# A change to a kernel

A Trainium2 kernel in raw Bass. Each change is traced through the code before it is run; then its result is given, and at the end why.

## The inputs

From the reference program:

~~~python
kernel_name = 'mk_gnn_preln_d4_gnn_r32_0d3510'
~~~

The reference program's inputs, by name, type and shape:

~~~text
x: float32 [3125, 128]
src: int32 [103125]
dst: int32 [103125]
edge_attr_16: float32 [103125, 16]
edge_weight: float32 [103125]
L0_gnn_W: float32 [128, 128]
L0_gnn_b: float32 [128]
L1_gnn_Wq: float32 [4, 128, 32]
L1_gnn_Wk: float32 [4, 128, 32]
L1_gnn_Wv: float32 [4, 128, 32]
L2_gnn_W_self: float32 [2, 128, 128]
L2_gnn_b_self: float32 [2, 128]
L2_gnn_W_neigh: float32 [2, 128, 128]
L2_gnn_b_neigh: float32 [2, 128]
L2_gnn_layer_bias: float32 [2, 128]
L2_gnn_W_agg: float32 [128, 128]
L2_gnn_b_agg: float32 [128]
L3_gnn_W: float32 [128, 128]
L3_gnn_edge_w: float32 [16, 128]
L3_gnn_b: float32 [128]
~~~

## The kernel

This version passes the check below. Parts that the changes do not touch are left out, as marked.

~~~python
from contextlib import ExitStack
from itertools import count
import concourse.bass as bass
from concourse import mybir
from concourse.alu_op_type import AluOpType as ALU
F32 = mybir.dt.float32
BF16 = mybir.dt.bfloat16
I32 = mybir.dt.int32
ACT = mybir.ActivationFunctionType
AX = mybir.AxisListType
N = 3125
E = 103125
D = 128
P = 125
TILES = N // P
WIN = 5
WINDOWS = N // WIN
WPT = P // WIN
# ... lines 19 to 33 left out
HEADS, HID = 4, 32
# ... lines 35 to 40 left out
COLS = 20
# ... lines 42 to 64 left out
def chained(eng, sem, start=0):
    done = [start]
    def link(ins):
        done[0] += 1
        ins.then_inc(sem, 1)
        eng.wait_ge(sem, done[0])
# ... lines 71 to 78 left out
def start_rows(eng, out, in_, done):
    eng.dma_start(out[0:EVEN], in_[0:EVEN]).then_inc(done, 16)
    eng.dma_start(out[EVEN:P], in_[EVEN:P]).then_inc(done, 16)
# ... lines 82 to 89 left out
def layer_norm(nc, dve, link, X, norm, var_ready, std_ready, inv_ready):
    stats, mv, rstd, lift = norm
    for s, (a, b) in enumerate(NORM_PARTS):
# ... lines 93 to 102 left out
def scale_rows(nc, act, X, H, norm, var_ready, std_ready, inv_ready, h_ready):
    stats, mv, rstd, lift = norm
    for s, (a, b) in enumerate(NORM_PARTS):
# ... lines 106 to 113 left out
def window_starts(nc, T, starts, X, ident, ones, iota, iota_tile, irregular, sort):
    JOINT, PIECES = 4, 9
    WIDE = TILES + 1
    PADDED = (CHUNKS + JOINT - 1) // JOINT * JOINT
    SIDE = JOINT * WIDE
    assert PADDED % (JOINT * PIECES) == 0 and WPT == TILES
    used = []
    with ExitStack() as c:
# ... lines 122 to 142 left out
        before = e(nc.sbuf_tensor(unique("before"), [TILES, TILES], F32))
        pairs = e(nc.sbuf_tensor(unique("pairs"), [SIDE, SIDE], F32))
# ... lines 145 to 147 left out
        first = e(nc.sbuf_tensor(unique("first"), [TILES, WPT], F32))
# ... lines 149 to 176 left out
        def vector(dve):
# ... lines 178 to 188 left out
            blocks = ident[0:SIDE, 0:SIDE].rearrange("p (j h) -> p j h", h=WIDE)
            link(nc.vector.tensor_reduce(fold[:], blocks.rearrange("p j h -> p h j"), axis=AX.X, op=ALU.add))
            link(nc.vector.tensor_reduce(same[:], blocks, axis=AX.X, op=ALU.add))
# ... lines 192 to 224 left out
            link(nc.vector.tensor_tensor(first[:], upto[:], hist[:], ALU.subtract))
            link(nc.vector.tensor_scalar(first[:], first[:], off_ps[:, 0:1], float(E - SEEN), ALU.add, ALU.min))
            link(nc.vector.tensor_copy(first_i[:], first[:]))
            marks["starts"] = count[0]
            link(nc.vector.tensor_scalar(end[:], upto[:], off_ps[:, 0:1], None, ALU.add))
            link(nc.vector.scalar_tensor_tensor(over[:], first[:], 1.0, end[:], ALU.mult, ALU.subtract))
# ... lines 231 to 237 left out
        def _(pe):
# ... lines 239 to 252 left out
            for k, n in enumerate((P, EGROUPS // EG, TILES)):
# ... lines 254 to 256 left out
        def _(sp):
# ... lines 258 to 260 left out
            with nc.allow_non_contiguous_dma(reason="an edge a row, and two of every edge group"):
# ... lines 262 to 265 left out
            with nc.allow_non_contiguous_dma(reason="runs of twenty edges, and one destination of every block"):
# ... lines 267 to 299 left out
def place_batches(nc, T, pool, sort, slots, first, end):
    fetch_batch(nc, T, sort, first)
    for b in range(first, end):
# ... lines 303 to 311 left out
def fetch_weights(sp, T, W, raw, parts, raw_in, rest_in):
    sources = (T["L0_gnn_W"], T["L2_gnn_W_self"][0], T["L2_gnn_W_self"][1], T["L2_gnn_W_neigh"][0],
               T["L2_gnn_W_neigh"][1], T["L2_gnn_W_agg"])
    for k, w in enumerate(sources):
        sp.dma_start(raw[:, k, :], w).then_inc(raw_in, 16)
    for k, name in enumerate(("Wq", "Wk", "Wv")):
# ... lines 318 to 321 left out
    for k, b in enumerate(rows):
        sp.dma_start(parts[0:1, 2 * k:2 * k + 2, :], b.rearrange("(o l) d -> o l d", o=1)).then_inc(rest_in, 16)
    for k, name in enumerate(("L0_gnn_b", "L2_gnn_b_agg", "L3_gnn_b")):
# ... lines 325 to 328 left out
        ins = nc.tensor.transpose(flipped[:, k // 4, (k % 4) * D:(k % 4 + 1) * D], raw[:, k, :], ident[:])
    ins.then_inc(turned, 1)
def keep_weights(nc, dve, W, parts, flipped, rest_in, turned, moved):
    dve.wait_ge(turned, 1)
    for k, name in enumerate(TURNED):
# ... lines 334 to 338 left out
def edge_slots(nc, T, W, starts, X, H, norm, ident, keys, w_parts, w_last16, w_last, steps, gathered, ones, irregular, sort, slots,
# ... lines 340 to 342 left out
    with ExitStack() as c:
# ... lines 344 to 346 left out
        rows = e(nc.sbuf_tensor(unique("rows"), [P, BLOCKS, KINDS - 1, SEEN], I32))
# ... lines 348 to 376 left out
        HALF = COLS // 2
# ... lines 378 to 384 left out
        nothing = e(nc.sbuf_tensor(unique("nothing"), [FULL, LISTS * SLOT], F32))
# ... lines 386 to 416 left out
        def _(pool):
# ... lines 418 to 433 left out
            for b in range(BLOCKS):
                for k, name in enumerate(("src", "dst", "edge_weight")):
# ... lines 436 to 441 left out
        def _(dve):
# ... lines 443 to 457 left out
            for b in range(SORT_BLOCKS):
                for k in range(2):
                    first, n = k * HALF, COLS - k * HALF
                    ins = nc.vector.tensor_tensor(alike[k][:, b].rearrange("p d (c e) -> p d c e", e=2),
                                                  list_of2[:, b, first:first + HALF].unsqueeze(2).broadcast_to([P, HALF, n // 2, 2]),
                                                  list_of[:, b, first:].rearrange("p (c e) -> p c e", e=2).unsqueeze(1)
# ... lines 464 to 553 left out
        def _(act):
            scale_rows(nc, act, X, H, norm, var_ready, std_ready, inv_ready, h_ready)
            for b in range(BLOCKS):
                for h in range(2):
                    act.wait_ge(turn_done, 2 * b + h + 1)
                    for k, out in enumerate((src_f, dst_in, weight)):
                        out = out[:].rearrange("p (w h) -> p h w", h=2)[:, h, b * P:(b + 1) * P]
                        nc.scalar.copy(out, turned[:, h, k * P:(k + 1) * P]).then_inc(copied, 1)
# ... lines 562 to 564 left out
            for k in range(2):
                if k:
                    act.wait_ge(rest_ready, 1)
                nc.scalar.copy(w_last16[:, :, k], tenth).then_inc(rounded, 1)
                nc.scalar.copy(w_parts[:, :, k], twice).then_inc(rounded, 1)
    return used
def adjacency(nc, T, counts, logs, weightsT, ident, keys, w_parts, w_last, steps, out_degree, in_parts, sort, slots, used_before):
    G = 2 * GRP
    ROUNDS = (TILES + 3) // 4
    after = [[0, 1], [2, 3], [4], [5], [6]]
# ... lines 575 to 579 left out
    with ExitStack() as c:
# ... lines 581 to 596 left out
        weighed = sem("pairs_weighed")
# ... lines 598 to 613 left out
        def known(t):
            return isinstance(t, int)
        def has(t):
            return not known(t) or t >= 0
# ... lines 618 to 642 left out
        def _(dve):
# ... lines 644 to 651 left out
            def tile(t, u):
                for q in range(NGRP):
                    b = (NGRP * u + q) % 2
                    if has(t - 1):
# ... lines 656 to 659 left out
                    if has(t - 1) or q >= 2:
# ... lines 661 to 663 left out
                    nc.vector.tensor_tensor(pair_weight[:, b, :, 0:WEIGHED].rearrange("p k g (a e) -> p k g a e", e=2),
                                            pair.unsqueeze(1).broadcast_to([P, 3, WEIGHED, FULL // 2, 2]),
                                            twice(w_parts, 3, WEIGHED, t, q).rearrange("p (k g) a e -> p k g a e", k=3),
                                            ALU.mult).then_inc(weighed, 1)
                    for back, p in DROPS[q]:
                        if has(t - back):
# ... lines 670 to 678 left out
        def _(pe):
# ... lines 680 to 695 left out
            def tile(t, u):
                for q in range(NGRP):
# ... lines 698 to 704 left out
                    pe.wait_ge(weighed, t * NGRP + (q + 1))
# ... lines 706 to 713 left out
                    if q == 0 and has(t - 2):
                        ins = sum_degrees(t - 2, u, b)
                    ins.then_inc(grouped, 1)
                    if has(t - 1):
# ... lines 718 to 725 left out
        def _(act):
# ... lines 727 to 729 left out
            def keep_degrees(t, b):
                nc.scalar.copy(row_of(degree_parts, t), built[b][0:P, SPARE:SPARE + TILES]).then_inc(summed, 1)
            def copy_round(t, u, r):
# ... lines 733 to 740 left out
                for p, (first, end) in enumerate(PIECES):
                    if r == first and has(t - 2):
                        act.wait_ge(log_stored[p][u], (t - u) * 16)
                nc.scalar.activation(log[:, u, here], flipped[0:P, b, 0:n], ACT.Ln, bias=tiny[:]).then_inc(straight, 1)
            def scale_last_pair(t, u, q):
                b = (NGRP * u + q) % 2
                act.wait_ge(made, t * NGRP + (q + 1))
                if has(t - 1) or q >= 2:
# ... lines 749 to 752 left out
            def tile(t, u):
                scale_last_pair(t, u, 0)
                act.wait_ge(free, t + 1)
                for q in range(NGRP):
# ... lines 757 to 762 left out
                    for c, out in enumerate((cT, wT)):
                        o = out[:, u, 0:N].rearrange("p (a w k) -> p w a k", w=WPT, k=WIN)[:, q * GRP:(q + 1) * GRP]
                        if c == 0 and q == 0 and has(t - 2):
                            keep_degrees(t - 2, b)
                        nc.scalar.copy(o, seen[:, :, c]).then_inc(copied, 1)
                    if has(t - 1):
# ... lines 769 to 777 left out
        def _(sp):
# ... lines 779 to 796 left out
            def tile(t, u):
                if has(t - 2):
                    turned_landed(t - 2, u)
                if has(t - 1):
                    landed(t - 1, 1 - u)
                for back, p in order:
                    if has(t - back):
# ... lines 804 to 806 left out
                if has(t - 1):
# ... lines 808 to 813 left out
            for p, (first, end) in enumerate(PIECES):
# ... lines 815 to 823 left out
def general_adjacency(nc, T, counts, logs, weightsT, iota, iota_tile, out_degree, in_parts):
# ... lines 825 to 827 left out
    with ExitStack() as c:
# ... lines 829 to 863 left out
        with nc.Fori(0, TILES) as t:
            with nc.Fori(0, TILES) as a:
                with nc.Block() as block:
# ... lines 867 to 899 left out
                    def _(pe):
                        def step(k, first=False, last=False):
                            pe.wait_ge(made, k * 2 + 4)
                            for j in range(STEP):
                                edge = dict(start=first and j == 0, stop=last and j == STEP - 1)
# ... lines 905 to 907 left out
                        step(0, first=True)
# ... lines 909 to 917 left out
                    def _(sp):
                        sp.wait_ge(copied, 1)
                        sp.wait_ge(logged, 2)
                        with nc.allow_non_contiguous_dma(reason="a block of a wider array"):
                            for k, out in enumerate((logs, weightsT, counts)):
# ... lines 923 to 947 left out
def move_tiles(nc, act, XT, flipped, turned, moved, before):
    for r, a0, n in quads():
        act.wait_ge(turned, before + r + 1)
        nc.scalar.copy(XT[:, a0 * P:(a0 + n) * P], flipped[:, r % 2, 0:n * P]).then_inc(moved, 1)
def gcn_layer(nc, T, counts, X, H, W, ones, out_degree, sort, slots, used_before):
    BUFS = 5
    own = []
    with ExitStack() as c:
# ... lines 956 to 987 left out
        def _(act):
# ... lines 989 to 991 left out
            for k in range(7):
                n = min(512, N - 512 * k)
                if k % 2:
                    nc.scalar.copy(aggT[:, 512 * k:512 * k + n], agg[:, k, 0:n]).then_inc(agg_moved, 1)
# ... lines 996 to 1021 left out
        def _(pe):
            pe.sem_inc(used, BUFS)
            nc.tensor.matmul(last[:, 0:D], ones[0:1, 0:P], W["bias"][0:1, 0, :], start=True, stop=True).then_inc(bias_done, 1)
            def turn(i, first=False, last_turn=False):
                for u in range(BUFS):
                    pe.wait_ge(scaled_done, i * BUFS + (u + 1))
                    pe.wait_ge(loaded[u], i * 32 + 32)
                    for k in range(7):
                        n = min(512, N - 512 * k)
                        ins = nc.tensor.matmul(agg[:, k, 0:n], scaled[:, u, :], block_in[:, u, 512 * k:512 * k + n],
                                               start=(first and u == 0), stop=(last_turn and u == BUFS - 1))
                    ins.then_inc(used, 1)
            turn(0, first=True)
# ... lines 1035 to 1046 left out
def regular_gcn_layer(nc, T, counts, X, H, W, ones, out_degree, sort, slots, used_before):
    BUFS = 5
    own = []
    with ExitStack() as c:
# ... lines 1051 to 1085 left out
        def _(act):
# ... lines 1087 to 1089 left out
            for k in range(7):
                n = min(512, N - 512 * k)
                if k % 2:
                    nc.scalar.copy(aggT[:, 512 * k:512 * k + n], agg[:, k, 0:n]).then_inc(agg_moved, 1)
# ... lines 1094 to 1127 left out
        def _(pe):
            pe.sem_inc(used, BUFS)
            nc.tensor.matmul(last[:, 0:D], ones[0:1, 0:P], W["bias"][0:1, 0, :], start=True, stop=True).then_inc(bias_done, 1)
            def turn(i, first=False, last_turn=False):
                for u in range(BUFS):
                    pe.wait_ge(scaled_done, i * (5 * BUFS) + 5 * (u + 1))
                    pe.wait_ge(loaded[u], i * 32 + 32)
                    for j in range(3):
                        for k in range(7):
                            n = min(512, N - 512 * k)
                            ins = nc.tensor.matmul(agg[:, k, 0:n], parts[:, u, j, :], block_in[:, u, 512 * k:512 * k + n],
                                                   start=(first and u == 0 and j == 0),
                                                   stop=(last_turn and u == BUFS - 1 and j == 2))
                    ins.then_inc(used, 1)
            turn(0, first=True)
# ... lines 1143 to 1202 left out
def project(nc, HT, W, QT, keysT, V):
# ... lines 1204 to 1207 left out
    with ExitStack() as c:
# ... lines 1209 to 1242 left out
        def _(act):
# ... lines 1244 to 1246 left out
            for r, a0, m in quads():
                if r % 2:
                    act.wait_ge(v_ready, r + 1)
                    act.wait_ge(v_moved, r)
                    nc.scalar.copy(V[:, a0:a0 + m, :].rearrange("p a d -> p (a d)"), out[0:P, 2 + r % 2, 0:m * D]).then_inc(v_moved, 1)
# ... lines 1252 to 1267 left out
def fetch_last_layer(nc, T, sp, last):
    with nc.allow_non_contiguous_dma(reason="runs of five edges, and one destination of every group"):
# ... lines 1270 to 1275 left out
    for half in range(2):
        for k in range(2):
            at = half * SECOND_ROWS + k * SLOT
            sp.dma_start(last["quad_mix"][at:at + EDIM, k, :], T["L3_gnn_edge_w"]).then_inc(last["in"], 16)
LAST_LOADS = 3 + EG + 4 + 1
def attention(nc, T, logs, keysT, X, H, QT, V, ident, last):
    PW = 4 * P
    PIECE = 2 * PW
    PAIR = 2 * HID
    GROUPS = len(quads())
    LAST = GROUPS - 1
    PIECES = [(p, PIECE * p, min(PIECE, N - PIECE * p)) for p in range((N + PIECE - 1) // PIECE)]
    TAIL = PIECES[-1][2]
# ... lines 1289 to 1297 stand in the diff
    with ExitStack() as c:
        e = c.enter_context
        sem = recorded_semaphores(nc, e, used)
        log_in = e(nc.sbuf_tensor(unique("log_in"), [P, N], F32))
        key = e(nc.sbuf_tensor(unique("key"), [D, 2, 2, P], F32))
        extra = e(nc.sbuf_tensor(unique("score"), [P, 2 * HEADS - 1, N], F32))
        rows = [H[:].rearrange("p t d -> p (t d)")[:, 0:N]] + [extra[:, k] for k in range(2 * HEADS - 1)]
        score = [rows[HEADS * u:HEADS * (u + 1)] for u in range(2)]
        one_by_one = {(0, 0)}
        def both_heads(u, first):
            k = HEADS * u + first - 1
            return extra[:, k:k + 2]
        rise = e(nc.sbuf_tensor(unique("rise"), [P, 2, 2 * PIECE], F32))
        weighed = e(nc.sbuf_tensor(unique("weighed"), [P, RING, HEADS, P], F32))
        peaks = e(nc.sbuf_tensor(unique("peaks"), [P, 2, HEADS, 2, len(PIECES)], F32))
        tiny = e(nc.sbuf_tensor(unique("tiny"), [P, 1], F32))
        shift = e(nc.sbuf_tensor(unique("shift"), [P, 2, HEADS], F32))
        total = e(nc.sbuf_tensor(unique("total"), [P, 2, HEADS], F32))
        share = e(nc.sbuf_tensor(unique("share"), [P, HEADS], F32))
        mixed_copy = e(nc.sbuf_tensor(unique("mixed_copy"), [D, P], F32))
        raw = e(nc.psum_tensor(unique("raw"), [P, HEADS, 512], F32))
# ... lines 1319 to 1325 stand in the diff
        tensor_go = sem("tensor_go")
        scored = sem("scored")
        risen = sem("risen")
        summed = sem("logs_added")
        added = sem("rise_added")
        shifted = sem("shifted")
        steepened = sem("peaks_steepened")
        tiny_made = sem("tiny_made")
        totalled = sem("totals_kept_positive")
        exped = sem("exped")
        turned = sem("probs_turned")
        moved_act = sem("moved_by_act")
        moved_dve = sem("moved_by_dve")
        valued = sem("values_summed")
        mix_copied = sem("mix_copied")
        mix_turned = sem("mix_turned")
        norm_steps = sem("norm_steps")
        finished = sem("finished")
        block = e(nc.Block())
        def known(t):
# ... lines 1346 to 1357 stand in the diff
            with eng.Fori(1, TILES // 2) as i:
                body(i * 2, 0)
                body(i * 2 + 1, 1)
            body(TILES - 1, 0)
            body(TILES, 1)
            body(TILES + 1, 0)
        def wait_moved(eng, t, a):
            if a in BY_ACT:
                eng.wait_ge(moved_act, t * len(BY_ACT) + by_act[a + 1])
            else:
                eng.wait_ge(moved_dve, t * (TILES - len(BY_ACT)) + by_dve[a + 1])
        def wait_slot(eng, t, a):
            if a >= RING:
                eng.wait_ge(valued, t * TILES + (a - RING + 1))
            elif not (known(t) and t == 0):
                before = TILES - 1 if a == 0 else TILES - 1 - RING + a
                eng.wait_ge(valued, t * TILES + (before + 1 - TILES))
        @block.sync
        def _(sp):
# ... lines 1377 to 1390 left out
            with nc.allow_non_contiguous_dma(reason="a part of a wider row"):
# ... lines 1392 to 1395 left out
                def tile(t, u):
                    next_logs(t)
                    sp.wait_ge(scored, t * GROUPS + GROUPS)
# ... lines 1399 to 1406 left out
        def _(pe):
            def score_group(t, u, g):
                if g == 0:
                    pe.wait_ge(key_loaded[u], (t - u) * 32 + 64)
                if not (known(t) and t == 0 and g == 0):
                    pe.wait_ge(risen, t * (2 * GROUPS) + 2 * g)
                    pe.wait_ge(summed, t * SUMS + 2 * g)
                pe.sem_inc(tensor_go, 1)
                if g < LAST:
                    for i in range(2):
                        for j in range(2):
                            part = slice(j * PAIR + i * HID, j * PAIR + (i + 1) * HID)
                            ins = nc.tensor.matmul(raw[:, 2 * i + j, 0:PW], key[part, u, g % 2, :], QT[part, PW * g:PW * (g + 1)],
                                                   start=True, stop=True)
                else:
                    for h in range(HEADS):
# ... lines 1423 to 1468 stand in the diff
        def _(act):
# ... lines 1470 to 1479 stand in the diff
                                         raw[:, 2 * half:2 * half + 2, 0:n], ACT.Relu, scale=1.0 / SLOPE - 1.0).then_inc(risen, 1)
            def exp_head(t, u, k):
                h = (2, 3, 0, 1)[k]
                act.wait_ge(added, t * (2 * GROUPS) + (2 * (GROUPS - 1) + k // 2 + 1))
                if k == 0:
                    act.wait_ge(shifted, t + 1)
                    if not (known(t) and t == 0):
                        act.wait_ge(finished, t * 1)
                nc.scalar.activation(score[u][h], score[u][h], ACT.Exp, bias=shift[:, u, h:h + 1],
                                     accum_out=total[:, u, h:h + 1]).then_inc(exped, 1)
            def steepen(t, u):
                act.wait_ge(summed, t * SUMS + SUMS)
                nc.scalar.activation(peaks[:, u, :, 1, :], peaks[:, u, :, 0, :], ACT.Copy, scale=1.0 / SLOPE).then_inc(steepened, 1)
            def keep_positive(t, u):
                act.wait_ge(exped, t * HEADS + HEADS)
                nc.scalar.activation(total[:, u, :], total[:, u, :], ACT.Relu, bias=tiny[:]).then_inc(totalled, 1)
# ... lines 1496 to 1502 stand in the diff
                nc.scalar.copy(mixed_copy[:], mixedT).then_inc(mix_copied, 1)
            def tile(t, u):
                for g in range(GROUPS):
                    if has(t):
# ... lines 1507 to 1525 stand in the diff
        def _(dve):
            def add_logs(t, u, g):
                p, at, w = PIECES[g // 2]
                dve.wait_ge(scored, t * GROUPS + (g + 1))
                dve.wait_ge(log_loaded[p], t * 32 + 32)
                if not (known(t) and t < 2):
                    dve.wait_ge(turned, t * TILES + (min(8 * p + 8, TILES) - 2 * TILES))
                dve.sem_inc(vector_go, 1)
                order = (1, 0) if g < LAST else (2, 3, 0, 1)
                for k in order:
                    if k == 0:
                        dve.wait_ge(risen, t * (2 * GROUPS) + (2 * g + 1))
                        dve.sem_inc(vector_go, 1)
                    if g < LAST:
                        h = 2 * (g % 2) + k
                        halves = lambda x: x[:, at:at + w].rearrange("p (j n) -> p j n", j=2)
                        seen = raw[:, 2 * k:2 * k + 2, 0:PW]
                    else:
                        h = k
                        halves = lambda x: x[:, at:at + w]
                        seen = raw[:, h, 0:w]
                    nc.vector.tensor_tensor_reduce(out=halves(score[u][h]), in0=seen, in1=halves(log_in[:]), scale=1.0, scalar=FLOOR,
                                                   op0=ALU.add, op1=ALU.max, accum_out=peaks[:, u, h, 0, p:p + 1]).then_inc(summed, 1)
            def find_shift(t, u):
                dve.wait_ge(steepened, t + 1)
                if not (known(t) and t < 2):
                    dve.wait_ge(exped, t * HEADS - HEADS)
                nc.vector.tensor_reduce(shift[:, u, :], peaks[:, u].rearrange("p h s n -> p h (s n)"), axis=AX.X, op=ALU.max,
                                        negate=True).then_inc(shifted, 1)
# ... lines 1555 to 1561 stand in the diff
                dve.wait_ge(norm_steps, t + 1)
                dve.wait_ge(mix_turned, t + 2)
                own = row_of(X, t) if not known(t) else X[:, t, :]
                for h in range(HEADS):
                    head = slice(h * HID, (h + 1) * HID)
                    ins = nc.vector.scalar_tensor_tensor(own[:, head], mixed[:, head], share[:, h:h + 1], own[:, head], ALU.mult, ALU.add)
# ... lines 1568 to 1582 stand in the diff
            dve.sem_inc(finished, 1)
            all_tiles(dve, tile)
        @block.gpsimd
        def _(pool):
            def tile(t, u):
                for g in range(GROUPS):
# ... lines 1589 to 1596 stand in the diff
                            h = 2 * (g % 2) + 1 - k
                            nc.gpsimd.tensor_tensor(score[u][h][:, here], score[u][h][:, here],
                                                    rise[:, b, PIECE * (1 - k):PIECE * (2 - k)], ALU.add).then_inc(added, 1)
                            continue
                        pool.wait_ge(summed, t * SUMS + (2 * g + 2 * k + 2))
                        risen_pair = rise[:, b, TAIL * first:TAIL * (first + 2)].rearrange("p (k n) -> p k n", k=2)
                        if (u, first) in one_by_one:
                            nc.gpsimd.tensor_tensor(score[u][first][:, here], score[u][first][:, here], risen_pair[:, 0], ALU.add)
                            nc.gpsimd.tensor_tensor(score[u][first + 1][:, here], score[u][first + 1][:, here], risen_pair[:, 1],
                                                    ALU.add).then_inc(added, 1)
                        else:
                            pair = both_heads(u, first)[:, :, here]
                            nc.gpsimd.tensor_tensor(pair, pair, risen_pair, ALU.add).then_inc(added, 1)
# ... lines 1610 to 1630 left out
def fetch_weight_slice(sp, weightsT, ring, loaded, chunk, first, n):
# ... lines 1632 to 1634 left out
    start_rows(sp, ring[:, slot, 0:n, :], weightsT[first:first + n, :, cols].rearrange("t p c -> p t c"), loaded[slot])
def weighted_layers(nc, T, weightsT, ring, loaded, X, H, HT, Z, W, ones, per_node, ident, sort, slots):
# ... lines 1637 to 1639 left out
    half = len(order[0])
# ... lines 1641 to 1643 left out
    for G, (step, t0, n) in enumerate(groups):
        mine = [(step, t, min(2, t0 + n - t)) for t in range(t0, t0 + n, 2)]
        pairs_of.append(range(len(pairs), len(pairs) + len(mine)))
        pairs += mine
    pairs_in_step = len(pairs) // 2
    place = [{t: k for k, (s, t, m) in enumerate(pairs) if s == step} for step in range(2)]
    with ExitStack() as c:
# ... lines 1651 to 1654 left out
        mixed = e(nc.sbuf_tensor(unique("mixed"), [P, 2, D], F32))
# ... lines 1656 to 1671 left out
        added = e(nc.semaphore(unique("rows_added")))
# ... lines 1673 to 1677 left out
        def _(sp):
            with nc.allow_non_contiguous_dma(reason="some columns of some tiles"):
                for G, (step, t0, n) in enumerate(groups):
                    if G < 2 or step == 1 and G - half < kept:
# ... lines 1682 to 1687 left out
        def _(act):
            for k, (step, t, m) in enumerate(pairs):
                act.wait_ge(turned, k + 1)
                nc.scalar.copy(HT[:, t * P:(t + m) * P], flipped[:, k % 2, 0:m * P]).then_inc(moved, 1)
        @block.vector
        def _(dve):
            link = chained(dve, row_steps)
            def total_group(G):
                step, t0, n = groups[G]
                dve.wait_ge(chunk_used, per * (G + 1))
                if step:
                    dve.wait_ge(moved, max(place[0][t] for t in range(t0, t0 + n, 2)) + 1)
                nc.vector.tensor_tensor(total[:, G % 2, 0:n * P], agg[:, G % 2, 0:n * P], HT[:, t0 * P:(t0 + n) * P],
                                        ALU.add).then_inc(totalled, 1)
            def make_rows(k):
# ... lines 1703 to 1707 left out
                for i in range(m):
                    ins = nc.vector.scalar_tensor_tensor(mixed[:, i, :], lin[:, k % 2, i, 0:D], per_node[:, t + i:t + i + 1],
                                                         self_part[:, i, :], ALU.mult, ALU.add)
                link(ins)
                nc.vector.scalar_tensor_tensor(into[:, t:t + m, :], mixed[:, 0:m, :], SLOPE, mixed[:, 0:m, :], ALU.mult,
                                               ALU.max).then_inc(rows_done, 1)
            def add_output(k):
                step, t, m = pairs[k]
                dve.wait_ge(multiplied, k - pairs_in_step + 1)
                nc.vector.tensor_tensor(X[:, t:t + m, :], X[:, t:t + m, :], out[:, 0:m, :], ALU.add).then_inc(added, 1)
# ... lines 1718 to 1730 left out
        def _(pe):
            for i, at in enumerate((3, 4, 1)):
                ins = nc.tensor.matmul(bias_ps[:, i, :], ones[0:1, 0:P], W["bias"][0:1, at, :], start=True, stop=True)
            ins.then_inc(bias_done, 1)
            def sum_slice(G, j):
# ... lines 1736 to 1741 left out
                if not (step and G - half < kept):
                    before = sum(1 for x in range(slot, chunk + 1, SLOTS2) if not half * per <= x < (half + kept) * per)
                    pe.wait_ge(loaded[slot], 32 * before)
                if step and G == half:
                    last = max(k for k, (s, t, m) in enumerate(pairs[:pairs_in_step])
# ... lines 1747 to 1777 left out
            def multiply_output(G):
                for k in pairs_of[G]:
                    step, t, m = pairs[k]
                    pe.wait_ge(moved, k + 1)
                    if k > pairs_in_step:
                        pe.wait_ge(added, k - pairs_in_step)
# ... lines 1784 to 1787 left out
            for G in range(len(groups) + 1):
                for j in range(per):
                    if G < len(groups):
                        sum_slice(G, j)
                    if G:
                        if j == 0:
                            apply_weights(G - 1)
                        elif j == 2:
                            turn_rows(G - 1)
                        elif j == 3 and groups[G - 1][0]:
                            multiply_output(G - 1)
def general_edges(nc, T, src_i, dst_i, dst_rel, attr, attrT, mix, index, gathered, message, acc, bias, ident,
                  iota, iota_tile, projected):
    with ExitStack() as c:
# ... lines 1802 to 1816 left out
        with nc.Fori(0, TILES) as t:
            with nc.Block() as block:
# ... lines 1819 to 1834 left out
                def _(pe):
                    pe.sem_inc(reduced, 1)
                    def group(g, first=False, last=False):
# ... lines 1838 to 1846 left out
                        for k in range(EG):
                            ins = nc.tensor.matmul(sums[:], message[:, 0, k, :], hot[:, k, :], start=first and k == 0,
                                                   stop=last and k == EG - 1)
                        ins.then_inc(reduced, 1)
                    group(0, first=True)
# ... lines 1852 to 1877 left out
def edge_layer(nc, T, X, HT, W, ones, ident, iota, iota_tile, irregular, projected, block_base, slots, last):
# ... lines 1879 to 1892 left out
    with ExitStack() as c:
        e = c.enter_context
        rows = e(nc.sbuf_tensor(unique("xw_rows"), [P, TILES, D], F32))
# ... lines 1896 to 1914 left out
        def load_block(sp, b):
            u = b % BLOCK_BUFFERS
            by_half = slots[b].rearrange("r (j l x) w -> r j l (x w)", l=2, x=2)
            for half in range(2):
                at = half * SECOND_ROWS
                sp.dma_start(pay[:, u, :, at:at + 2 * SLOT], by_half[:, :, half, :]).then_inc(slots_in[u], 16)
# ... lines 1921 to 1927 left out
        with ExitStack() as c1:
# ... lines 1929 to 1950 left out
            def _(pool):
# ... lines 1952 to 1958 left out
                for half in range(2):
                    nc.gpsimd.affine_select(out=ramp[:, 2 * half:2 * half + 2], in_=ramp[:, 2 * half:2 * half + 2],
                                            compare_op=ALU.not_equal, fill=1.0, base=-EDIM - half * SECOND_ROWS,
# ... lines 1962 to 2001 left out
            def _(act):
                for r, a0, n in quads():
                    act.wait_ge(multiplied, r + 1)
                    nc.scalar.copy(rows[:, a0:a0 + n, :].rearrange("p a d -> p (a d)"), lin[:, r % 2, 0:n * D]).then_inc(copied, 1)
                def round_list(r):
                    _, s0, n = fours[r]
                    act.wait_ge(listed, r + 1)
                    nc.scalar.copy(table[:, s0:s0 + n, 0, :], strided[:, r % 2, 0:n * D].rearrange("p (s d) -> p s d", d=D)
                                   ).then_inc(rounded, 1)
                def round_rest(r):
                    _, s0, n = fours[r]
                    act.wait_ge(left, 2 * r if r else 1)
                    nc.scalar.copy(table[:, s0:s0 + n, 1, :], rest[:, r % 3, 0:n, :]).then_inc(rounded, 1)
# ... lines 2015 to 2046 left out
        with ExitStack() as c2:
# ... lines 2048 to 2061 left out
            HALF = EG * D // 2
# ... lines 2063 to 2072 left out
            added = e(nc.semaphore(unique("sums_added")))
# ... lines 2074 to 2088 left out
            def _(sp):
# ... lines 2090 to 2104 left out
                with nc.allow_non_contiguous_dma(reason="runs of five edges"):
# ... lines 2106 to 2116 left out
            def _(act):
                def keep_slots(r):
# ... lines 2119 to 2121 left out
                    nc.scalar.copy(pay_t16[:, r % 2, :], tr_ps[:, 0:FULL]).then_inc(s_kept, 1)
                    nc.scalar.copy(pay_t[:, r % 2, :], tr_ps[:, 0:FULL]).then_inc(s_kept, 1)
                def copy_mixed(r):
                    act.wait_ge(s_mixed, r + 1)
                    need(act, s_sent, r - 1)
                    nc.scalar.copy(edge_mix[:, r % 2, :].rearrange("p (l n) -> p l n", l=2), mixed_ps[:, :, 0:2 * D]
                                   ).then_inc(s_copied, 1)
                def keep_attributes(g):
                    act.wait_ge(turned, g + 1)
                    need(act, factored, g - 1)
                    nc.scalar.copy(attrT[:, g % 2, :], flat).then_inc(kept, 1)
# ... lines 2133 to 2143 left out
            def _(pe):
# ... lines 2145 to 2158 left out
                def mix_attributes(r):
                    need(pe, s_copied, r)
                    for half in range(2):
                        rows = slice(half * SECOND_ROWS, half * SECOND_ROWS + 2 * SLOT)
                        ins = nc.tensor.matmul(mixed_ps[:, half, 0:2 * D], pay_t[rows, r % 2, :],
# ... lines 2164 to 2190 left out
                def factors(g):
                    pe.wait_ge(kept, g + 1)
                    need(pe, made, g)
                    need(pe, added, g)
# ... lines 2195 to 2227 left out
            def _(dve):
# ... lines 2229 to 2260 left out
                def add_item(g):
                    base = dve.value_load(base_i[0:1, FIRST + g:FIRST + g + 1], min_val=0, max_val=N - 1)
                    dve.wait_ge(reduced, g + 1)
                    need(dve, added, g)
                    need(dve, s_added, blocks_added[0])
                    nc.vector.tensor_tensor(acc[:, bass.ds(base, SPAN)], acc[:, bass.ds(base, SPAN)], sums, ALU.add).then_inc(added, 1)
                    items_added[0] += 1
                def add_block(b):
# ... lines 2269 to 2271 left out
                    need(dve, added, items_added[0])
# ... lines 2273 to 2295 left out
        with ExitStack() as c3:
# ... lines 2297 to 2299 left out
            added = e(nc.semaphore(unique("acc_added")))
# ... lines 2301 to 2303 left out
            def _(pe):
                for r, a0, n in quads():
                    if r >= 2:
                        pe.wait_ge(added, r - 1)
# ... lines 2308 to 2311 left out
            def _(dve):
                for r, a0, n in quads():
                    dve.wait_ge(turned, r + 1)
                    part = X[:, a0:a0 + n, :].rearrange("p a d -> p (a d)")
                    nc.vector.tensor_tensor(part, part, back[:, r % 2, 0:n * D], ALU.add).then_inc(added, 1)
            @block.sync
            def _(sp):
                out = T["out"].rearrange("(t p) f -> p t f", p=P)
                for r, a0, n in quads():
                    sp.wait_ge(added, r + 1)
                    start_rows(sp, out[:, a0:a0 + n, :], X[:, a0:a0 + n, :], stored)
                sp.wait_ge(stored, 32 * len(quads()))
def program(nc, T):
# ... lines 2325 to 2337 left out
    with ExitStack() as whole:
# ... lines 2339 to 2398 left out
        with sb("HT", [D, LISTS * DEPTH]) as HT:
            with ExitStack() as steps:
# ... lines 2401 to 2404 left out
                def first_weights(sp):
                    with nc.allow_non_contiguous_dma(reason="some columns of some tiles"):
# ... lines 2407 to 2431 left out
~~~

## The check

Each version is built for the chip and then run in the instruction-level simulator with its race detector on. The run must end, and the outputs must be finite and agree with the reference within bounds. A version can fail by a data race, a semaphore race, a deadlock, NaN or inf, wrong values, a read of memory that it has not written, or a refusal by the build. The simulator fills memory that was never written with NaN and refuses most reads of bytes that still belong to an earlier tile.

## Change 1, to the kernel above

~~~diff
--- before.py
+++ after.py
@@ -1289,9 +1289,15 @@
     SUMS = 2 * LAST + HEADS
     assert LAST == 2 * (len(PIECES) - 1) and TAIL == P
     RING = 6
-    VALUES = ((12, 13, 14, 15), (16, 17, 18), (19, 20, 21), (22, 23, 24), (0, 1, 2, 3), (4, 5, 6, 7), (8, 9, 10, 11))
-    LATE = 4
-    BY_ACT = (0, 2, 3, 4, 6, 7, 8, 10, 11)
+    TURNS_OLD = ((8, 9, 10, 11), (12, 13, 14, 15), (16, 17, 18, 19), (20, 21, 22, 23), (24,), (), ())
+    TURNS_NEW = ((), (), (), (), (0, 1, 2), (3, 4, 5), (6, 7))
+    SUMS_OLD = ((3, 4, 5, 6, 7), (8, 9, 10, 11, 12), (13, 14, 15), (16, 17, 18, 19, 20), (21, 22, 23, 24), (), ())
+    SUMS_NEW = ((), (), (), (), (), (0, 1, 2), ())
+    MIX_STEP = LAST
+    MIX_AFTER = 6
+    COPY_STEP = 4
+    SWAPPED = LAST - 1
+    BY_ACT = (0, 4, 5, 7)
     by_act = [sum(1 for x in BY_ACT if x < a) for a in range(TILES + 1)]
     by_dve = [a - by_act[a] for a in range(TILES + 1)]
     used = []
@@ -1319,7 +1325,9 @@
         probsT = e(nc.psum_tensor(unique("probsT"), [P, 3, 512], F32))
         values_ps = e(nc.psum_tensor(unique("mixed_values"), [D, 512], F32))
         mixedT = values_ps[:, 0:P]
-        mixed = probsT[:, 0, 0:D]
+        bank_turn = lambda a: a if a <= MIX_AFTER else a + 1
+        before_in_bank = {bank_turn(a): a for a in range(TILES)}
+        mixed = probsT[:, (MIX_AFTER + 1) % 3, 0:D]
         key_loaded = [sem(f"key_loaded{u}") for u in range(2)]
         log_loaded = [sem(f"log_loaded{p}") for p in range(len(PIECES))]
         vector_go = sem("vector_go")
@@ -1346,12 +1354,8 @@
             return isinstance(t, int)
         def has(t):
             return not known(t) or 0 <= t < TILES
-        def values_of(t, g):
-            if g < LATE:
-                return (t - 2, VALUES[g]) if has(t - 2) else (t, ())
-            return (t - 1, VALUES[g]) if has(t - 1) else (t, ())
-        def values_before(t, g):
-            return values_of(t, g - 1) if g else values_of(t - 1, GROUPS - 1)
+        def blocks(old, new, t, u, g):
+            return ([(t - 2, u, a) for a in old[g] if has(t - 2)] + [(t - 1, 1 - u, a) for a in new[g] if has(t - 1)])
         def all_tiles(eng, body):
             body(0, 0)
             body(1, 1)
@@ -1423,46 +1427,51 @@
                         head = slice(h * HID, (h + 1) * HID)
                         ins = nc.tensor.matmul(raw[:, h, 0:TAIL], key[head, u, h // 2, :], QT[head, PW * g:N], start=True, stop=True)
                 ins.then_inc(scored, 1)
+            def wait_bank(t, place):
+                if place == MIX_AFTER + 4:
+                    pe.wait_ge(finished, t + 1)
+                    wait_moved(pe, t, before_in_bank[place - 6])
+                elif place >= 3:
+                    wait_moved(pe, t, before_in_bank[place - 3])
+                elif not (known(t) and t == 0):
+                    wait_moved(pe, t - 1, (23, 24, 22)[place])
             def turn_probs(t, u, a):
                 if a == 0:
                     pe.wait_ge(exped, t * HEADS + HEADS)
-                if a >= 3:
-                    wait_moved(pe, t, a - 3)
-                elif not (known(t) and t == 0):
-                    wait_moved(pe, t - 1, (24, 22, 23)[a])
-                if a == 6 and not (known(t) and t == 0):
-                    pe.wait_ge(finished, t + 1)
-                b = a % 3
+                place = bank_turn(a)
+                wait_bank(t, place)
                 for h in range(HEADS):
-                    ins = nc.tensor.transpose(probsT[:, b, h * P:(h + 1) * P], score[u][h][:, a * P:(a + 1) * P],
+                    ins = nc.tensor.transpose(probsT[:, place % 3, h * P:(h + 1) * P], score[u][h][:, a * P:(a + 1) * P],
                                               ident[0:P, 0:P])
                 ins.then_inc(turned, 1)
             def sum_values(t, a):
                 wait_moved(pe, t, a)
+                if a == 0 and not (known(t) and t == 0):
+                    pe.wait_ge(mix_copied, t * 1)
                 for h in range(HEADS):
                     ins = nc.tensor.matmul(mixedT[h * HID:(h + 1) * HID], V[:, a, h * HID:(h + 1) * HID],
                                            weighed[:, a % RING, h, :], start=(a == 0), stop=(a == TILES - 1))
                 ins.then_inc(valued, 1)
             def turn_mixed(t):
                 if has(t + 1):
-                    wait_moved(pe, t + 1, 3)
+                    wait_bank(t + 1, MIX_AFTER + 1)
                 pe.wait_ge(mix_copied, t + 1)
                 nc.tensor.transpose(mixed, mixed_copy[:], ident[:]).then_inc(mix_turned, 1)
             def tile(t, u):
                 for g in range(GROUPS):
-                    if g == LATE + 1 and has(t - 2):
-                        turn_mixed(t - 2)
                     if has(t):
                         score_group(t, u, g)
-                    of, now = values_of(t, g)
-                    of_u = u if g < LATE else 1 - u
-                    was, done = values_before(t, g)
-                    for a in now[:2]:
-                        turn_probs(of, of_u, a)
-                    for a in done:
-                        sum_values(was, a)
-                    for a in now[2:]:
-                        turn_probs(of, of_u, a)
+                    turns = blocks(TURNS_OLD, TURNS_NEW, t, u, g)
+                    for of, of_u, a in turns:
+                        if a <= MIX_AFTER or g != MIX_STEP:
+                            turn_probs(of, of_u, a)
+                    if g == MIX_STEP and has(t - 2):
+                        turn_mixed(t - 2)
+                    for of, of_u, a in turns:
+                        if a > MIX_AFTER and g == MIX_STEP:
+                            turn_probs(of, of_u, a)
+                    for of, _, a in blocks(SUMS_OLD, SUMS_NEW, t, u, g):
+                        sum_values(of, a)
             pe.sem_inc(mix_turned, 1)
             all_tiles(pe, tile)
         @block.scalar
@@ -1470,10 +1479,13 @@
             def raise_group(t, u, g):
                 b = (GROUPS * u + g) % 2
                 act.wait_ge(scored, t * GROUPS + (g + 1))
-                if not (known(t) and t == 0 and g < 2):
-                    act.wait_ge(added, t * (2 * GROUPS) + 2 * (g - 1))
                 n = PW if g < LAST else TAIL
                 for half in range(2):
+                    if not (known(t) and t == 0 and g < 2):
+                        if g == 0:
+                            act.wait_ge(added, t * (2 * GROUPS) + (half - 3))
+                        elif half == 0:
+                            act.wait_ge(added, t * (2 * GROUPS) + 2 * (g - 1))
                     if half == 1:
                         act.wait_ge(summed, t * SUMS + 2 * g + (1 if g < LAST else 2))
                     nc.scalar.activation(rise[:, b, 2 * n * half:2 * n * (half + 1)].rearrange("p (k n) -> p k n", k=2),
@@ -1496,7 +1508,7 @@
             def move_probs(t, u, a):
                 act.wait_ge(turned, t * TILES + (a + 1))
                 wait_slot(act, t, a)
-                nc.scalar.copy(weighed[:, a % RING].rearrange("p h d -> p (h d)"), probsT[:, a % 3, 0:PW]).then_inc(moved_act, 1)
+                nc.scalar.copy(weighed[:, a % RING].rearrange("p h d -> p (h d)"), probsT[:, bank_turn(a) % 3, 0:PW]).then_inc(moved_act, 1)
             def copy_mixed(t):
                 act.wait_ge(valued, t * TILES + TILES)
                 act.wait_ge(mix_turned, t + 1)
@@ -1507,19 +1519,15 @@
                         raise_group(t, u, g)
                         if g == LAST:
                             steepen(t, u)
-                    of, now = values_of(t, g)
-                    of_u = u if g < LATE else 1 - u
-                    mine = [a for a in now if a in BY_ACT]
-                    for a in mine[:1]:
-                        move_probs(of, of_u, a)
-                    if g == LATE and has(t - 2):
+                    for of, of_u, a in blocks(TURNS_OLD, TURNS_NEW, t, u, g):
+                        if a in BY_ACT:
+                            move_probs(of, of_u, a)
+                    if g == COPY_STEP and has(t - 2):
                         copy_mixed(t - 2)
                     if g < HEADS and has(t - 1):
                         exp_head(t - 1, 1 - u, g)
                     if g == HEADS and has(t - 1):
                         keep_positive(t - 1, 1 - u)
-                    for a in mine[1:]:
-                        move_probs(of, of_u, a)
             act.wait_ge(tiny_made, 1)
             all_tiles(act, tile)
         @block.vector
@@ -1555,7 +1563,7 @@
             def move_probs(t, u, a):
                 dve.wait_ge(turned, t * TILES + (a + 1))
                 wait_slot(dve, t, a)
-                nc.vector.tensor_copy(weighed[:, a % RING].rearrange("p h d -> p (h d)"), probsT[:, a % 3, 0:PW]).then_inc(moved_dve, 1)
+                nc.vector.tensor_copy(weighed[:, a % RING].rearrange("p h d -> p (h d)"), probsT[:, bank_turn(a) % 3, 0:PW]).then_inc(moved_dve, 1)
             def finish(t, u):
                 dve.wait_ge(totalled, t + 1)
                 nc.vector.reciprocal(share[:], total[:, u, :]).then_inc(norm_steps, 1)
@@ -1568,15 +1576,13 @@
                 ins.then_inc(finished, 1)
             def tile(t, u):
                 for g in range(GROUPS):
-                    if g == LATE + 1 and has(t - 2):
-                        finish(t - 2, u)
                     if has(t):
                         add_logs(t, u, g)
-                    of, now = values_of(t, g)
-                    of_u = u if g < LATE else 1 - u
-                    for a in now:
+                    for of, of_u, a in blocks(TURNS_OLD, TURNS_NEW, t, u, g):
                         if a not in BY_ACT:
                             move_probs(of, of_u, a)
+                    if g == MIX_STEP and has(t - 2):
+                        finish(t - 2, u)
                     if g == LAST and has(t):
                         find_shift(t, u)
             nc.vector.memset(tiny[:], TINY).then_inc(tiny_made, 1)
@@ -1589,8 +1595,8 @@
                     b = (GROUPS * u + g) % 2
                     p, at, w = PIECES[g // 2]
                     here = slice(at, at + w)
-                    for k, first in enumerate((2, 0)):
-                        if k == 0:
+                    for at_once, (k, first) in enumerate(((0, 2), (1, 0)) if g != SWAPPED else ((1, 0), (0, 2))):
+                        if at_once == 0:
                             pool.wait_ge(risen, t * (2 * GROUPS) + (2 * g + 2))
                         if g < LAST:
                             pool.wait_ge(summed, t * SUMS + (2 * g + k + 1))
~~~

### Trace

1. The diff, hunk by hunk.
 - Constants: `VALUES`/`LATE` give way to `TURNS_OLD/NEW` and `SUMS_OLD/NEW`. `MIX_STEP=6`, `MIX_AFTER=6`, `COPY_STEP=4`, `SWAPPED=5`, `BY_ACT=(0,4,5,7)`.
 - PSUM: `bank_turn`, `before_in_bank`; `mixed` moves to `probsT` bank 7%3=1.
 - `blocks` replaces `values_of`.
 - PE: `wait_bank`, a `mix_copied` wait in `sum_values`, a new order in `tile`.
 - ACT: `raise_group` splits its `added` wait for g=0; moves read `bank_turn(a) % 3`; new order.
 - DVE: the same bank index; `finish` at step 6.
 - Pool: at g=5 the two adds swap.

2. Sizes: TILES=25, N=3125, GROUPS=7, LAST=6, SUMS=16, PIECES widths 1000,1000,1000,125. Bodies run 0, 1, 2..23 in the loop, 24, 25, 26. The assert holds: 6 = 2*(4-1) and TAIL=125.

3. Does every block get turned and summed once, in order? For one tile s, turns are body s+1: g4 0-2, g5 3-5, g6 6-7; body s+2: g0 8-11, g1 12-15, g2 16-19, g3 20-23, g4 24. Sums: body s+1 g5 0-2; body s+2 g0 3-7, g1 8-12, g2 13-15, g3 16-20, g4 21-24. At g4 `blocks` lists old before new, so 24 of s precedes 0 of s+1, and `turned` and `valued` stay monotone. ACT moves 0; 4,5; 7, while DVE moves 1,2; 3; 6; 8..24. Both are ascending, four and 21 per tile, as `wait_moved` counts. Body 26 has only old work of tile 24. Closed.

4. PSUM banks of `probsT`. Places are a for a≤6 and a+1 after; place 7 is the mix.
 - Bank 1 holds places 1,4,7,10,...,25. Bank 0 ends at place 24 (a=23), bank 1 at 25 (a=24), bank 2 at 23 (a=22). `(23, 24, 22)[place]` matches.
 - Place 3 waits a=0, 4 waits 1, 5 waits 2, 6 waits 3. Mix place 7 waits `before_in_bank[4]`=4. Place 8 (a=7) waits 5. Place 9 (a=8) waits 6. Place 10 (a=9) waits `finished` and a=4. Place 11 (a=10) waits before[8]=7; place 12 waits before[9]=8.
 - No lookup of the missing key 7 occurs, because place 10 takes the first branch. The moves read `bank_turn(a) % 3`, the bank written by `place % 3`.

5. Does `finished >= t+1` at place 10 name the right mix? The mix between places 4 and 10 of tile s is `turn_mixed(s-1)`, body s+1, g6. `dve.sem_inc(finished, 1)` starts at 1, and finish(s-1) brings it to s+1. For s=0 the initial 1 suffices and there is no mix. In body 26 `turn_mixed(24)` skips `wait_bank`, but `pe.wait_ge(mix_copied, t + 1)` follows ACT's wait on all 25 `valued`, each after its move, so bank 1 has been read. PE and DVE are kept off one bank, which the Trainium skill's PSUM page demands.

6. Is `mixedT` overwritten before its copy? Sum 0 of s runs at body s+1 g5. `pe.wait_ge(mix_copied, t * 1)` asks for s copies, those of tiles 0..s-1. ACT makes copy s-1 at body s+1 g4. That copy waits for `mix_turned` ≥ s: initial 1 plus the turns of 0..s-2 gives s, done in body s g6. So `mixed_copy` is also free. Closed by that new wait.

7. Ring slots. Move a≥6 waits for sum a-6. Moves 0..5 wait for sums 24,19,20,21,22,23 of the previous tile, the last users of slots 0..5. Correct.

8. Can PE and the movers lock? Body t, with real waits:
 - g0: turn 11 waits move 8, which waits sum 2 (body t-1 g5). Move 9 waits sum 3, issued after turn 11; nothing in g0's turns waits for move 9.
 - g1: turn 12 waits move 9 (sum 3), turn 15 waits move 12 (sum 6). Sums 3-7 are earlier on PE.
 - g2: turn 16 waits move 13 (sum 7), turn 19 waits 16 (sum 10); earlier.
 - g3: turn 20 waits 17 (sum 11), turn 23 waits 20 (sum 14). Sums through 15 are done.
 - g4: turn 24 waits 21 (sum 15), turn 0 waits 23 (sum 17), turn 1 waits 24 (sum 18), turn 2 waits 22. Then sums 21-24 release ACT's move 0.
 - g5: turns 3,4,5 wait moves 0,1,2. Sum 0 needs the copy, which ACT reaches after move 0.
 - g6: turn 6 waits move 3, the mix waits move 4 and the copy, turn 7 waits move 5. Moves 4 and 5 are in ACT's g5.

9. Do score steps close a cycle with these moves? `score_group` g waits for `risen` 2g and `summed` 2g; ACT and DVE do those at the start of step g-1, before their moves. DVE's add at k==0 waits for the rise of half 0, which ACT reaches after its step g-1 moves. The hardest is body t+1 g0: ACT must pass move 7, which needs turn 7, which needs the mix, which needs ACT's copy at g4 and move 4 at g5; all earlier. Turn 9 needs finish(t-2), in DVE's g6 after move 6 and before `find_shift`; `totalled` t-1 came from body t-1 g4. `find_shift` needs `steepened`, placed before ACT's move 7. Turn 0 of t-1 needs four exps, done in ACT's g0-3. No cycle.

10. Are score pieces overwritten before being turned? `add_logs(t)` waits for `turned` of tile t-2 at 8, 16, 24, 25 for p=0..3, that is at g0, g2, g4, g6. PE supplies 8 by body t-1 g6, 16 by g1, 24 by g3, 25 by g4. Neither a hazard nor a hang follows.

11. The rise buffer. b=(7u+g)%2, so group 0 of t shares with group 5 of t-1. Fourteen adds per tile: five groups make 10, g5's first makes 11. Half 0 waits 14t-3, the 11th; half 1 waits 14t-2, the 12th. With the swap, g5's first add has k=1 and reads `rise[:, b, 0:1000]`, exactly what half 0 writes. Its wait is `summed` 2g+2, and DVE's order (1,0) makes that the even head h=2, which is h=2*1+1-1. The other has k=0, 2g+1, h=3. Group 6 is unswapped, so heads 2,3 are still count 13, as `exp_head` wants. g=1 waits 14t, all of g6. Queue order on Pool alone is not relied on for cross-core reads: each elementwise add reads its own partitions.

12. Last consumers: exp k=0 waits for `finished` ≥ s in body s+1; finish(s-2) in body s g6 gives s. In body 25, exp_head(24) needs 24 and finish(22) in body 24 gives it. `total[:, u]` is safe. The sync lines and the pool's remaining lines are left out; the diff does not alter them, and the `scored`/`summed` counts that the printed sync and DVE lines use are unchanged.

13. Build: PSUM stays at 4+3+1 banks and no SBUF is added. New operands are the same instruction forms with another bank. Symbolic waits such as `(t-1)*1` mirror the existing `finished, t * 1`.

14. Weighing: no fault was found. The riskiest access is the mix in bank 1 followed by turn 9, closed by `pe.wait_ge(finished, t + 1)` at place `MIX_AFTER + 4`. Next is the early half 0 rise, closed by the swapped add at count 14t-3. The forecast is a pass, with residual risk in omitted lines.

Verdict before the run: it passes the check (chance of passing: 90 in 100).

### Result

The version passed the check. It also gave the right result on a Trainium2 chip.

## Why change 1 passed

A near version failed with a data race:

~~~text
PsumBankConflict: PSUM bank conflict (core 0): PE WRITE(probsT_292) and the earlier Activation READ(probsT_292) both use PSUM bank 5, partitions 0-31, and nothing orders them: the earlier instruction is Activation instruction #1141 and engine PE is only synchronized with Activation instructions through #1139.
Prior Instruction I-8682 : ACT TensorCopy wait:S[values_summed_314]>=2 out=[dt.float32@weighed_284_set+500:[[3000, 125], [1, 500]]] in=[dt.float32@probsT_292_set+512:[[1536, 125], [1, 500]]]  update:S[moved_by_act_312]++1
[cut]
~~~

From that version to this one:

~~~diff
--- before.py
+++ after.py
@@ -1509,5 +1509,5 @@
                 act.wait_ge(turned, t * TILES + (a + 1))
                 wait_slot(act, t, a)
-                nc.scalar.copy(weighed[:, a % RING].rearrange("p h d -> p (h d)"), probsT[:, a % 3, 0:PW]).then_inc(moved_act, 1)
+                nc.scalar.copy(weighed[:, a % RING].rearrange("p h d -> p (h d)"), probsT[:, bank_turn(a) % 3, 0:PW]).then_inc(moved_act, 1)
             def copy_mixed(t):
                 act.wait_ge(valued, t * TILES + TILES)
@@ -1564,5 +1564,5 @@
                 dve.wait_ge(turned, t * TILES + (a + 1))
                 wait_slot(dve, t, a)
-                nc.vector.tensor_copy(weighed[:, a % RING].rearrange("p h d -> p (h d)"), probsT[:, a % 3, 0:PW]).then_inc(moved_dve, 1)
+                nc.vector.tensor_copy(weighed[:, a % RING].rearrange("p h d -> p (h d)"), probsT[:, bank_turn(a) % 3, 0:PW]).then_inc(moved_dve, 1)
             def finish(t, u):
                 dve.wait_ge(totalled, t + 1)
~~~

The easiest place to break is the bank map. From a=7 on, `bank_turn(a)` is a+1, leaving place 7 (bank 1) for the mix, so writer and reader must use the same shifted bank. PE writes `probsT[:, place % 3, ...]`; the movers keep in step with `probsT[:, bank_turn(a) % 3, 0:PW]`.

The near version read `a % 3`. Its named ACT read has wait `values_summed` ≥ 2, `weighed` offset 500 (slot 1) and `probsT` offset 512 (bank 1). That fits the move of a=7 in tile 0, whose data PE had put in bank 2 (place 8). The conflicting PE write is likely turn 9, place 10, also bank 1. `wait_bank` makes it wait for `finished` ≥ 1, met by the initial increment, and for move 4, not move 7. PE's sync through #1139 fits the `risen` wait of the next body's first score group: steepen and move 7 follow that rise, giving #1141.

With the shifted read, move 7 uses bank 2, and place 11 waits for it through `before_in_bank[8]`. The deciding rule is the PSUM page's: two engines must not use one bank and quadrant unordered; the message applies it. Wrong values from `a % 3` are likely, not run to a comparison.

The trace in hindsight. The forecast was right. Step 4 decided it: it set the movers' `bank_turn(a) % 3` against the writer's `place % 3` and recounted the waits, place 8 on move 5, place 10 on `finished` and move 4, place 11 on move 7. Steps 5 and 6 close the mix bank and `mixedT`, and step 11 the early half 0 rise at 14t-3.

Step 12 relied on sync and pool lines that are left out. The pass settles in the simulator the possible cycles of steps 8 and 9 and the residual doubt of step 14; the chip run gave the right result separately.

To carry over. When a change inserts an extra user into a rotation of PSUM banks, check that every writer, every reader on each engine and every reuse wait takes its bank from the same shifted index, starting with the first block after the insertion.
